# A change to a kernel

A Trainium2 kernel in raw Bass. Each change is traced through the code before it is run; then its result is given, and at the end why.

## The inputs

The reference program's inputs, by name, type and shape:

~~~text
x: float32 [8, 512, 32, 32]
L0_conv_Wq: float32 [512, 512]
L0_conv_bq: float32 [512]
L0_conv_Wk: float32 [512, 512]
L0_conv_bk: float32 [512]
L0_conv_Wv: float32 [512, 512]
L0_conv_bv: float32 [512]
L1_conv_weight: float32 [512, 512, 3, 3]
L1_conv_bias: float32 [512]
L1_conv_mask_weight: float32 [512]
L1_conv_filter: float32 [512, 1]
~~~

## The kernel

This version passes the check below. Parts that the changes do not touch are left out, as marked.

~~~python
from contextlib import ExitStack
import numpy as np
import concourse.bass as bass
from concourse import mybir
F32 = mybir.dt.float32
F16 = mybir.dt.float16
I32 = mybir.dt.int32
ALU = mybir.AluOpType
ACT = mybir.ActivationFunctionType
AX = mybir.AxisListType
P = 128
B, C, HW = 8, 512, 32
S = HW * HW
NC = C // P
HALF = 512
TOK = 128
# ... lines 17 to 20 left out
HPI = S // TOK
HPH = HALF // TOK
GRP = 16
WSCALE = 256.0
# ... lines 25 to 34 left out
PAIRS = B // 2
K8 = 2 * NC
PW = HW + 2
TJ = HW // 4
BLK = PW * (TJ + 1)
RK = 4 * BLK
NPOS = 6
U_AT = (0, 2, 3, 4, 5, 1)
VN = K8 * PW * TJ
B_Q, B_K, B_CONV, B_MASKW, B_FILT = 0, 4, 8, 12, 16
class Count:
# ... lines 46 to 52 left out
    def value(self):
        return self.n if self.i is None else self.i * self.per + self.n
# ... lines 55 to 60 left out
def ring_items(u, nxt, prev, v_units, stat):
# ... lines 62 to 67 left out
    if u in stat:
        at["d"].append(("stat", stat.index(u)))
    if prev and u == 2:
        at["d"].append(("den", 0))
    if prev == "direct":
        at["d"] = [x for x in at["d"] if x[0] != "den"]
    return at
# ... lines 75 to 99 stand in the diff
    x1 = nc.dram_tensor("x1_scratch", (B, C, S), F32, kind="Internal").ap()
    u_dram = nc.dram_tensor("u_scratch", (P, NPOS * 2, UQ * UC), F16, kind="Internal").ap()
    u_unit = u_dram.rearrange("p a (q n) -> q p a n", n=UC)
    x1_pair = x1.rearrange("(g i) (c p) s -> g c p i s", p=P, i=2)
# ... lines 104 to 107 left out
    with top:
        def sem(name):
            return top.enter_context(nc.semaphore(name))
# ... lines 111 to 113 left out
        prm = sb(top, "prm", [P, 20], F32)
# ... lines 115 to 136 left out
        s1 = {n: sem(n) for n in (
            "w_loaded0", "w_loaded1", "w_hi_done", "w_split", "x_loaded", "x_first0", "x_first1", "x_first2",
            "x_first3", "xr_loaded0", "xr_loaded1", "kb_clear", "fixed_set", "xn_ready", "xn_hi", "xn_split",
            "qk_ready", "qk_out", "qk_full", "qk_split", "qk_moved", "ring_full", "ring_free",
# ... lines 141 to 143 left out
        def statistics(dve, signal, step, cols):
            def chain(ins):
                ins.then_inc(signal, 1)
                step.n += 1
# ... lines 148 to 173 left out
        S2_MOM, S2_AGG, S2_DEV, S2_STEPS = stat_steps(K8)
        def root(signal, end, cols):
# ... lines 176 to 179 left out
            g.tensor_tensor(rs, v, fixed[:, 0, 0:cols], ALU.pow).then_inc(signal, 1)
# ... lines 181 to 185 left out
            g.tensor_tensor(t, t, fixed[:, 0, 0:cols], ALU.mult).then_inc(signal, 1)
            g.wait_ge(signal, done + 4)
            g.tensor_tensor(t, t, fixed[:, 1, 0:cols], ALU.add).then_inc(signal, 1)
# ... lines 189 to 191 left out
            g.tensor_tensor(nb, gmv[:, 0:cols, 0], rs, ALU.mult).then_inc(signal, 1)
            g.wait_ge(signal, done + 7)
            g.tensor_tensor(nb, nb, fixed[:, 2, 0:cols], ALU.mult).then_inc(signal, 1)
# ... lines 195 to 203 left out
        xn32 = sb(st1, "xn32", [P, HALF], F32)
# ... lines 205 to 209 left out
        qk32 = sb(st1, "qk32", [P, 2, HALF], F32)
        val, xr, k_a, q_a, k_b, q_b = ([] for _ in range(6))
        for half in range(2):
# ... lines 213 to 216 left out
            own = [(val, "val", [P, HPH, C], F32), (xr, "xr", [P, NC, HALF], F32)] + [
                (v, name, [P, SEG, HALF], F16) for v, name in ((k_a, "k_a"), (q_a, "q_a"), (k_b, "k_b"), (q_b, "q_b"))]
            for v, name, shape, dt in own if half == 0 else own[2:] + own[:2]:
# ... lines 220 to 231 left out
        PER_RING = HPI * (16 + 1 + 1) + 2 * HPH + 2
        def tokens(s):
            return s // HPH, slice((s % HPH) * TOK, (s % HPH + 1) * TOK)
        st1.close()
        st2 = top.enter_context(ExitStack())
        tile2 = [sb(st2, f"tile2_{n}", [P, 2, S], F32) for n in range(2)]
        r_mem = sb(st2, "r_mem", [P, K8 * RK + TJ + 1], F32)
        tab_mem = sb(st2, "tab_mem", [P, 2, K8, 4 * (TJ + 1)], F32)
# ... lines 240 to 248 left out
        m_sum = sb(st2, "m_sum", [P, 512], F32)
        m_dif = sb(st2, "m_dif", [P, 512], F32)
        y = sb(st2, "y", [P, NC, 4, 512], F32)
# ... lines 252 to 258 stand in the diff
        r_flat = r_mem[:, 0:K8 * RK].rearrange("p (q k n) -> p k q n", k=K8, q=4)
        r_row, r_left = (r_mem[:, lo:lo + K8 * RK].rearrange("p (r w) -> p r w", w=TJ + 1) for lo in (0, TJ))
        r_blk = r_mem[:, 0:K8 * RK].rearrange("p (b n) -> p b n", n=BLK)
        QR = K8 * PW
        d_of = [r_left[:, 3 * QR - 1:4 * QR - 1, 0:TJ]] + [r_row[:, q * QR:(q + 1) * QR, 0:TJ] for q in range(4)] \
            + [r_row[:, 0:QR, 1:TJ + 1]]
# ... lines 265 to 268 left out
        def v_rows(v):
            return v.rearrange("p (r w) -> p r w", w=TJ)
        s2 = {n: sem(n) for n in (
# ... lines 272 to 278 stand in the diff
            return s2[f"free{pos % 2}"]
        def freed(pair, pos, co):
# ... lines 281 to 285 left out
        def _(sp):
# ... lines 287 to 290 left out
            sp.dma_start(prm[:], chan).then_inc(s_const, 16)
# ... lines 292 to 299 left out
            def move_qk(which, t, half, first=False):
# ... lines 301 to 306 left out
                for e in range(2):
                    src = slice(e * D, (e + 1) * D)
                    for dst, p0 in hi_to:
                        sp.dma_start(dst[half][p0:p0 + D, e::2, :], qk_hi[src, which]).then_inc(s1["qk_moved"], 16)
                    dst, p0 = lo_to
                    sp.dma_start(dst[half][p0:p0 + D, e::2, :], qk_lo[src, which]).then_inc(s1["qk_moved"], 16)
# ... lines 313 to 337 left out
            def load_x(img, n):
# ... lines 339 to 341 left out
                    sp.wait_ge(s_stat, img * STAT_STEPS + NC * n)
                if n == 3:
                    sp.wait_ge(s1["xn_hi"], 8 * img + 4)
# ... lines 345 to 360 stand in the diff
                if n >= NU:
                    m = n - NU
                    if m % 3 == 2:
                        sp.wait_ge(s2["conv_full"], NC * (m // 3 + 1))
# ... lines 365 to 368 left out
            def slot(img, s, prev=True, nxt=True, more=True, ahead=True):
                t = img * 2 + s // HPH
                r = s % HPH
                unit = len(UNIT_SLOTS) * img + (UNIT_SLOTS.index(s) if s in UNIT_SLOTS else 0)
                if s - 1 in UNIT_SLOTS:
                    k = UNIT_SLOTS.index(s - 1)
# ... lines 375 to 377 left out
                if s == 3 and more and ahead:
                    load_x(img + 1, 3)
                if s == 3 and more and not ahead:
                    sp.wait_ge(s1["xn_hi"], 8 * (B - 1) + 4)
# ... lines 382 to 400 stand in the diff
                    move_qk(1, t + 1, 1 - s // HPH)
                if r == 1 and (s < HPH or more):
                    sp.wait_ge(s1["x1_stored"], 16 + 16 * t)
                    if s < HPH:
# ... lines 405 to 407 left out
                    sp.dma_start(xr[1 - s // HPH][:], src).then_inc(s1[f"xr_loaded{1 - s // HPH}"], 16)
                if prev:
                    send_sums(img * HPI + s - 1)
                if s == 0 and ahead:
# ... lines 412 to 416 left out
                if nxt:
                    send_shift(img * HPI + s + 1, (s + 1) % HPI)
# ... lines 419 to 426 stand in the diff
                        store_x1(t - 1, img - 1, 1)
                    else:
# ... lines 429 to 443 left out
            for s in range(1, HPI):
                slot(B - 2, s, ahead=False)
            slot(B - 1, 0, ahead=False)
# ... lines 447 to 454 left out
            sp.wait_ge(s1["scores_full"], 16 * B * HPI)
            sp.wait_ge(s1["x1_stored"], 16 + 16 * 2 * B)
# ... lines 457 to 463 stand in the diff
                    sp.wait_ge(s2[f"y_stored{co % 2}"], 16 * uses)
                sp.dma_start(res[co % 2][:], x1_pair[pair, co]).then_inc(s2[f"res_in{co % 2}"], 16)
            def store_out(pair, co):
                sp.wait_ge(s2["final_done"], NC * pair + co + 1)
                if pair == PAIRS - 1 and co >= 2:
                    sp.dma_start(out_pair[pair, co], tile2[co % 2][:]).then_inc(s2[f"tile_stored{co % 2}"], 16)
                else:
                    sp.dma_start(out_pair[pair, co], res[co % 2][:]).then_inc(s2[f"y_stored{co % 2}"], 16)
            for pair in range(PAIRS):
                for pos in range(NPOS):
                    for ky in range(3):
                        n = 3 * (NPOS * pair + pos) + ky + 3
                        if n < 3 * NPOS * PAIRS:
# ... lines 477 to 487 left out
                        if at == (4, 0):
                            load_res(pair, 0)
                            load_res(pair, 1)
                            if pair == PAIRS - 1:
                                load_res(pair, 2)
                                load_res(pair, 3)
                        if pair == 0 and at == (0, 0) or 0 < pair + 1 < PAIRS - 1 and at == (5, 1):
                            nxt = 1 if at == (0, 0) else pair + 2
                            load_tile(nxt, 0)
                            load_tile(nxt, 1)
                        if pair < PAIRS - 1:
                            if at in ((0, 1), (0, 2)):
                                load_tile(pair + 1, 1 + ky)
                            if at == (2, 2):
                                load_tile(pair + 1, 4)
                                load_tile(pair + 1, 5)
            for co in range(NC):
                store_out(PAIRS - 1, co)
            for b in range(2):
                sp.wait_ge(s2[f"y_stored{b}"], 16 * (2 * PAIRS - 1))
                sp.wait_ge(s2[f"tile_stored{b}"], 16)
        @block.tensor
        def _(pe):
# ... lines 511 to 522 left out
            def first_pair_stat(k):
                dst = take()
                pe.wait_ge(s2["stat2_step"], (S2_AGG, S2_DEV)[k])
# ... lines 526 to 595 left out
            def weigh(h, s, kc):
                if kc == 0:
                    pe.wait_ge(s1["pv_out"], h + 1)
                    pe.wait_ge(s1["value_out"], h + 1)
# ... lines 600 to 609 left out
            def slot(img, s, prev=True, nxt=True, more=True):
# ... lines 611 to 614 left out
                for u in range(UNITS):
# ... lines 616 to 632 left out
                    if u == 0 and nxt and r == 3:
                        pe.wait_ge(s1["qk_moved"], 192 * (t + 2))
# ... lines 635 to 659 left out
            pe.wait_ge(s1["qk_moved"], 192)
# ... lines 661 to 678 left out
            def group_sum(pair, k):
                pe.wait_ge(s2["stat2_step"], S2_STEPS * pair + (S2_AGG, S2_DEV)[k])
                pe.wait_ge(free_sem(k), freed(pair - 1, k, NC - 1))
                statistics_sum(pe, bank_at(k, NC - 1), k, K8).then_inc(s2["sum2_full"], 1)
# ... lines 683 to 692 left out
            def bank_wait(pair, pos, co):
# ... lines 694 to 700 left out
                if g == 1 and co == 0:
                    pe.wait_ge(s1["pv_out"], B * HPI + 1)
            for pair in range(PAIRS):
                for pos in range(NPOS):
                    g = NPOS * pair + pos
                    last = g == NPOS * PAIRS - 1
                    pe.wait_ge(s2["v_split"], g + 1)
                    for ky in range(3):
# ... lines 709 to 711 left out
                        for co in range(NC):
# ... lines 713 to 715 left out
                            if ky == 2:
                                mm.then_inc(s2["conv_full"], 1)
# ... lines 718 to 721 left out
                    for co in range(NC) if last else ():
# ... lines 723 to 725 left out
                        mm.then_inc(s2["conv_full"], 1)
        @block.scalar
        def _(act):
            def normed(img, half, c, first=False):
# ... lines 730 to 745 left out
            def qk_evacuate(t, which, j, first=False):
# ... lines 747 to 750 left out
                act.activation(qk32[:, j % 2], src[:], ACT.Identity, bias=prm[:, col:col + 1],
                               scale=1.0 / WSCALE).then_inc(s1["qk_full"], 1)
                if j == 0 and not first:
                    act.wait_ge(s1["qk_moved"], 192 * t)
                act.activation(qk_hi[:, which, j], src[:], ACT.Identity, bias=prm[:, col:col + 1],
                               scale=1.0 / WSCALE).then_inc(s1["qk_out"], 1)
# ... lines 757 to 763 left out
            def evacuate_pv(h):
                act.wait_ge(s1["pv_done"], 8 + 16 * (h + 1))
                act.wait_ge(s1["o_done"], h + 1)
                act.activation(pv_sb[:], pv_bank[:], ACT.Copy).then_inc(s1["pv_out"], 1)
            def unit_first(q):
                act.wait_ge(s1["u_in"], 16 * q + 16)
                act.activation(u_g[:], u_g[:], ACT.Copy, scale=WSCALE).then_inc(s1["u_act"], 1)
# ... lines 771 to 779 left out
            def unit_third(q):
                act.wait_ge(s1["u_out2"], 16 * q + 16)
                act.wait_ge(s1["u_pool"], 9 + 9 * q + 8)
# ... lines 783 to 796 stand in the diff
                if g >= NV:
                    act.wait_ge(s2["conv_full"], NC * (g - NV + 1))
                act.activation(v_ring2[g % NV][:, 0], v32[:], ACT.Copy).then_inc(s2["v_cast"], 1)
            def evacuate_first(pair, pos, co):
                g = NPOS * pair + pos
                act.wait_ge(s2["conv_full"], NC * g + co + 1)
                if pair > 0:
                    act.wait_ge(s2["final_done"], NC * (pair - 1) + co + 1)
                act.activation(y[:, co, pos], bank_at(pos, co)[:], ACT.Copy,
                               scale=(1.0 / 1024, -1.0 / 1536, 0.0, 1.0 / 6144)[pos]).then_inc(free_sem(pos), 1)
            def slot(img, s, prev=True, more=True):
                h = img * HPI + s
                t = img * 2 + s // HPH
                r = s % HPH
                for u in range(UNITS):
# ... lines 812 to 816 left out
                    if r < 2 and u % 2 and (s < HPH or more) and (prev or s):
                        qk_evacuate(t + 1, r, u // 2)
                    if s in (2, 6) and more and u % 2:
                        normed(img + 1, s // HPH, u // 2)
                    if s in UNIT_SLOTS:
                        q = len(UNIT_SLOTS) * img + UNIT_SLOTS.index(s)
# ... lines 823 to 827 left out
                            unit_third(q)
                    if not more:
                        if (s, u) == TAIL_NORM[0]:
# ... lines 831 to 844 stand in the diff
            act.sem_inc(s1["exp_done"], 4)
            act.sem_inc(s1["qk_out"], 1)
            act.sem_inc(s1["pv_out"], 1)
# ... lines 848 to 850 left out
            act.activation(w_hi[:, 1].rearrange("p c n -> p (c n)"), stage[:, 0].rearrange("p c n -> p (c n)"),
                           ACT.Copy, scale=WSCALE).then_inc(s1["w_hi_done"], 1)
            act.wait_ge(s_const, 48)
            for c in range(NC):
                normed(0, 0, c, first=True)
# ... lines 856 to 858 left out
            for c in range(NC):
                normed(0, 1, c, first=True)
# ... lines 861 to 875 left out
            for pair in range(PAIRS):
                more = pair < PAIRS - 1
                g = NPOS * pair
# ... lines 879 to 883 left out
                    evacuate_first(pair, 1, co)
                cast_v(g + 5)
# ... lines 886 to 892 stand in the diff
                if more:
                    for n in range(K8):
# ... lines 895 to 898 left out
        def _(pool):
            def add_tile(h, s, kc):
# ... lines 901 to 904 left out
                nc.gpsimd.tensor_tensor(acc, in0, prob[:, (2 * kc + 1) % 8], ALU.add).then_inc(s1["sum1"], 1)
            def divide(h):
                pool.wait_ge(s1["pv_out"], 1 + h + 1)
                pool.wait_ge(s1["recip_in"], 32 * (h + 1))
                nc.gpsimd.tensor_tensor(den_sb[:], pv_sb[:], den_sb[:], ALU.mult).then_inc(s1["o_done"], 1)
            def residual(h, s):
# ... lines 911 to 913 left out
                nc.gpsimd.tensor_tensor(xr[half][:, :, tok], xr[half][:, :, tok], o_v, ALU.add)\
                    .then_inc(s1["resid_done"], 1)
            def unit_first(q):
# ... lines 917 to 919 left out
                nc.gpsimd.tensor_tensor(u_t[:, 0], u_g[:, 0], u_g[:, 1], ALU.add).then_inc(s1["u_pool"], 1)
                pool.wait_ge(s1["u_pool"], 9 * q + 9 + 2)
                nc.gpsimd.tensor_tensor(u_t[:, 1], u_t[:, 0], u_g[:, 2], ALU.subtract).then_inc(s1["u_pool"], 1)
                nc.gpsimd.tensor_tensor(u_t[:, 0], u_t[:, 0], u_g[:, 2], ALU.add).then_inc(s1["u_pool"], 1)
            def unit_second(q):
# ... lines 925 to 927 left out
                nc.gpsimd.tensor_tensor(u_g[:, 0], u_g[:, 0], u_g[:, 1], ALU.add).then_inc(s1["u_pool"], 1)
                pool.wait_ge(s1["u_pool"], 9 * q + 9 + 6)
                nc.gpsimd.tensor_tensor(u_t[:, 1], u_g[:, 0], u_g[:, 2], ALU.subtract).then_inc(s1["u_pool"], 1)
                nc.gpsimd.tensor_tensor(u_t[:, 0], u_g[:, 0], u_g[:, 2], ALU.add).then_inc(s1["u_pool"], 1)
            def unit_third(q):
                pool.wait_ge(s1["u_act"], 6 * q + 6)
                nc.gpsimd.tensor_tensor(u_w[2][:, :, 1], u_t[:], u_w[2][:, :, 0], ALU.subtract)\
                    .then_inc(s1["u_pool"], 1)
# ... lines 936 to 949 stand in the diff
                    .then_inc(s2["mask_out"], 1)
            def slot(img, s, prev=True, more=True):
# ... lines 952 to 968 stand in the diff
                        divide(h - 1)
                    if u == 7 and prev:
                        if s % HPH == 1:
                            pool.wait_ge(s1[f"xr_loaded{s // HPH}"], 16 * (img + 1))
                        residual(h - 1, (s - 1) % HPI)
                    if s in UNIT_SLOTS:
                        q = len(UNIT_SLOTS) * img + UNIT_SLOTS.index(s)
# ... lines 976 to 978 left out
                            unit_second(q)
                        if u == 7:
# ... lines 981 to 987 stand in the diff
            pool.wait_ge(s1["fixed_set"], 3)
            for v in (k_b[0], q_b[0]):
# ... lines 990 to 1010 left out
            for pair in range(1, PAIRS):
                root(s2["stat2_step"], S2_STEPS * (pair + 1), K8)
# ... lines 1013 to 1015 left out
        def _(dve):
# ... lines 1017 to 1025 left out
            moments2, aggregate2, centre2, finish2 = statistics(dve, s2["stat2_step"], step2, K8)
            def split_norm(img, half, c, first=False):
                src = psum_acc[:, c // 2, c % 2] if first else xn32[:]
# ... lines 1029 to 1039 left out
            def add_tile(h, s, kc):
# ... lines 1041 to 1044 left out
                dve.tensor_tensor(acc, in0, prob[:, (2 * kc) % 8], ALU.add).then_inc(s1["sum0"], 1)
# ... lines 1046 to 1062 left out
            def value_item(h, half, g):
                src = item()
                dve.scalar_tensor_tensor(out=val[half][:, g], in0=src[:], scalar=1.0 / WSCALE, in1=bv_row[:],
                                         op0=ALU.mult, op1=ALU.add).then_inc(s1["value_out"], 1)
                dve.wait_ge(s1["value_out"], h + 1)
# ... lines 1068 to 1091 left out
            def chain(ins):
                ins.then_inc(s2["mask_step"], 1)
                mstep.n += 1
# ... lines 1095 to 1110 stand in the diff
                dve.sem_inc(s2["tile_summed"], 1)
                own = slice(2 * c, 2 * c + 2)
                chain(dve.tensor_tensor(raw_w, raw, cst[:, C_ROWI + 1:C_ROWI + 1 + HW].unsqueeze(1).unsqueeze(1)
                                        .broadcast_to([P, 2, 2, HW]), ALU.mult))
                chain(dve.tensor_reduce(mxy[:, 2, own], raw[:, 0], AX.X, ALU.add))
                sync()
                chain(dve.tensor_reduce(mxy[:, 0:2, own], raw_w, AX.X, ALU.add))
            def tile_sums(pair, c):
                row_sums(pair, c)
                for i in range(2):
                    column_sums(pair, c, i)
                weigh_sums(pair, c)
            def group_sum(pair, k):
                dve.wait_ge(s2["sum2_full"], 2 * (pair - 1) + k + 1)
                (centre2, finish2)[k](bank_at(k, NC - 1), s2["sum2_free"])
# ... lines 1126 to 1129 left out
            def centres(pair):
                dve.wait_ge(s2["stat2_step"], S2_STEPS * (pair + 1))
                sync()
                chain(dve.tensor_tensor(mxy[:, 0:3], mxy[:, 0:3], rstd[:].unsqueeze(1).broadcast_to([P, 3, K8]), ALU.mult))
                sync()
                for a, n in ((0, HW * (HW + 1) // 2 * HW), (1, HW * (HW + 1) // 2 * HW), (2, S)):
                    chain(dve.scalar_tensor_tensor(out=mxy[:, a], in0=nbias[:], scalar=float(n), in1=mxy[:, a],
                                                   op0=ALU.mult, op1=ALU.add))
                sync()
                chain(dve.tensor_scalar(mxy[:, 2], mxy[:, 2], 1e-9, None, ALU.max))
                sync()
                chain(dve.reciprocal(mxy[:, 3], mxy[:, 2]))
                sync()
                for a in range(2):
                    chain(dve.tensor_tensor(mxy[:, a], mxy[:, a], mxy[:, 3], ALU.mult))
                sync()
                chain(dve.tensor_scalar(mxy[:, 0:2], mxy[:, 0:2], 1.0, float(HW), ALU.max, ALU.min))
                sync()
                chain(dve.tensor_scalar(mxy[:, 0:2], mxy[:, 0:2], ROUND, ROUND, ALU.add, ALU.subtract))
                sync()
                chain(dve.tensor_scalar(mxy[:, 0:2], mxy[:, 0:2], 2.0 / (HW - 1), -1.0 - 2.0 / (HW - 1),
                                        ALU.mult, ALU.add))
                sync()
            def make_tables(pair):
                if pair == 0:
                    dve.wait_ge(s1["qk_moved"], 192 * 2 * B)
                sync()
                chain(dve.tensor_tensor(wrow, table(C_ROWP, PW), over(mxy[:, 0], PW), ALU.subtract))
                chain(dve.tensor_tensor(wcol, table(C_COLP, 4 * (TJ + 1)), over(mxy[:, 1], 4 * (TJ + 1)),
                                        ALU.subtract))
                sync()
                for w in (wrow, wcol):
                    chain(dve.scalar_tensor_tensor(out=w, in0=w, scalar=-1.0, in1=w,
                                                   op0=ALU.mult, op1=ALU.max))
                sync()
                for w, n in ((wrow, PW), (wcol, 4 * (TJ + 1))):
                    w4 = w.rearrange("p (c i) w -> p c i w", i=2)
                    chain(dve.tensor_tensor(w4, w4, mwf[:].unsqueeze(2).unsqueeze(3).broadcast_to([P, NC, 2, n]),
                                            ALU.mult))
                sync()
                chain(dve.tensor_scalar(wrow, wrow, -1.0, 1.0, ALU.mult, ALU.add))
                sync()
                dve.sem_inc(s2["tables"], 1)
# ... lines 1173 to 1179 stand in the diff
                ins.then_inc(s2["v_step"], 1)
                vstep.n += 1
            def blend(out, a, f, b):
                return dve.scalar_tensor_tensor(out=v_rows(out), in0=a, scalar=f, in1=b, op0=ALU.mult, op1=ALU.add)
            def make_v(pair, pos):
                g = NPOS * pair + pos
# ... lines 1186 to 1205 left out
                elif pos in (1, 2):
                    ins = dve.tensor_tensor(v32[:], t_a[:], t_b[:], (ALU.add, ALU.subtract)[pos - 1])
# ... lines 1208 to 1210 left out
            def split_v(pair, pos):
                g = NPOS * pair + pos
                v = v_ring2[g % NV]
                dve.wait_ge(s2["v_cast"], g + 1)
                dve.wait_ge(s2["v_made"], g + 1)
                dve.tensor_tensor(v[:, 1], v32[:], v[:, 0], ALU.subtract).then_inc(s2["v_split"], 1)
            def y_chain(ins):
                ins.then_inc(s2["y_step"], 1)
                ystep.n += 1
            def y_sync():
                dve.wait_ge(s2["y_step"], ystep.n)
            def add_m(out, m, f, other):
                return dve.scalar_tensor_tensor(out=out, in0=m, scalar=f, in1=other, op0=ALU.mult, op1=ALU.add)
            def evacuate(pair, pos, co):
                dve.wait_ge(s2["conv_full"], NC * (NPOS * pair + pos) + co + 1)
                m = bank_at(pos, co)[:]
                y0, y1, y2, y3 = (y[:, co, k] for k in range(4))
                if pos == 2:
                    dve.wait_ge(free_sem(1), freed(pair, 1, co))
                    y_chain(add_m(y2, m, -1.0 / 1536, y1))
                    add_m(y1, m, 1.0 / 1536, y1).then_inc(free_sem(2), 1)
                    dve.wait_ge(free_sem(0), freed(pair, 0, co))
                    y_sync()
                    y_chain(dve.tensor_tensor(y0, y0, y2, ALU.add))
                elif pos == 4:
                    dve.wait_ge(free_sem(3), freed(pair, 3, co))
                    y_sync()
                    y_chain(add_m(m_sum[:], m, 1.0 / 6144, y3))
                    step_sum = ystep.n
                    add_m(m_dif[:], m, -1.0 / 6144, y3).then_inc(free_sem(4), 1)
                    dve.wait_ge(s2["y_step"], step_sum)
                    dve.wait_ge(free_sem(2), freed(pair, 2, co))
                    y_chain(dve.tensor_tensor(y0, y0, m_sum[:], ALU.add))
                    y_chain(add_m(y2, m_sum[:], 4.0, y2))
                    dve.wait_ge(free_sem(4), freed(pair, 4, co))
                    y_chain(add_m(y3, m_dif[:], 8.0, y1))
                    y_chain(add_m(y1, m_dif[:], 2.0, y1))
# ... lines 1248 to 1256 stand in the diff
                                         scalar=prm[:, B_CONV + co:B_CONV + co + 1], in1=v,
                                         op0=ALU.add, op1=ALU.add).then_inc(s2["final_done"], 1)
            def slot(img, s, prev=True, nxt=True, more=True, ahead=True):
                h = img * HPI + s
                t = img * 2 + s // HPH
                r = s % HPH
                proj = r < 3 and (s < HPH or more)
                for u in range(UNITS):
# ... lines 1265 to 1268 left out
                    for place in "abcd":
                        if place == "c":
                            if s in (2, 6) and more and u in (2, 4, 6):
                                split_norm(img + 1, s // HPH, u // 2 - 1)
                            if s in (3, 7) and more and u == 0:
                                split_norm(img + 1, s // HPH, 3)
# ... lines 1275 to 1280 left out
                        if place == "d" and u in (1, 2) and (s == 0 and ahead or s == 1 and more):
# ... lines 1282 to 1285 left out
                        for kind, a in items[place]:
                            if kind == "max":
                                max_item(h + 1, a)
                            elif kind == "value":
                                value_item(4 * (t + 1) + a, 1 - s // HPH, a)
# ... lines 1291 to 1299 left out
                    if s < HPH or more:
# ... lines 1301 to 1307 left out
                        if r == 2 and u == 0:
                            split_qk(t + 1, 1, 3)
                    if u == 4 and prev:
# ... lines 1311 to 1351 stand in the diff
            for v in (k_b[1], q_b[1]):
                dve.memset(words(v)[D:P], 0.0).then_inc(s1["kb_clear"], 1)
            for c in range(NC):
# ... lines 1355 to 1361 left out
            for n, k in enumerate((1, 0, 2)):
# ... lines 1363 to 1366 left out
                if n:
                    dve.tensor_scalar(hi, src, WSCALE, None, ALU.mult).then_inc(s1["w_hi_done"], 1)
                dve.wait_ge(s1["w_hi_done"], n + 1)
                dve.scalar_tensor_tensor(out=lo, in0=src, scalar=WSCALE, in1=hi,
# ... lines 1371 to 1378 left out
            for g in range(HPH):
# ... lines 1380 to 1403 left out
            for pair in range(PAIRS):
# ... lines 1405 to 1412 left out
                if more:
                    for i in range(2):
                        tile_moments(pair + 1, 0, i)
                split_v(pair, 3)
                if more:
                    tile_sums(pair + 1, 0)
                    for i in range(2):
                        tile_moments(pair + 1, 1, i)
                    tile_sums(pair + 1, 1)
                if pair > 0:
                    final(pair - 1, 2)
                    final(pair - 1, 3)
                make_v(pair, 4)
                if more:
                    for c in (2, 3):
                        for i in range(2):
                            tile_moments(pair + 1, c, i)
                    aggregate2()
                split_v(pair, 4)
# ... lines 1432 to 1435 left out
                split_v(pair, 5)
# ... lines 1437 to 1439 left out
                for co in range(NC):
                    evacuate(pair, 2, co)
# ... lines 1442 to 1447 left out
                for co in range(NC):
                    evacuate(pair, 4, co)
                    if co == 0 and more:
                        split_v(pair + 1, 0)
                        make_v(pair + 1, 1)
                if more:
# ... lines 1454 to 1461 stand in the diff
    c[:, C_ID:C_ID + P] = np.eye(P)
    c[:, C_GRP:C_GRP + P] = np.kron(np.eye(P // GRP), np.full((GRP, GRP), 1.0 / GRP))
    c[:, C_ONE:C_ONE + D] = 1.0
    lin = np.linspace(-1.0, 1.0, HW)
    c[:, C_ROWI + 1:C_ROWI + 1 + HW] = np.arange(1, HW + 1)
    c[:, C_ROWP + 1:C_ROWP + 1 + HW] = lin
    for q in range(4):
        lo = q * (TJ + 1)
        c[:, C_COLI + lo:C_COLI + lo + TJ] = np.arange(1, HW + 1)[q::4]
        c[:, C_COLP + lo:C_COLP + lo + TJ] = lin[q::4]
    return c
def kernel(**inputs):
# ... lines 1474 to 1497 left out
    return r.results[0]["out"].reshape(B, C, HW, HW)
~~~

## The check

Each version is built for the chip and then run in the instruction-level simulator with its race detector on. The run must end, and the outputs must be finite and agree with the reference within bounds. A version can fail by a data race, a semaphore race, a deadlock, NaN or inf, wrong values, a read of memory that it has not written, or a refusal by the build. The simulator fills memory that was never written with NaN and refuses most reads of bytes that still belong to an earlier tile.

## Change 1, to the kernel above

~~~diff
--- before.py
+++ after.py
@@ -75,25 +75,28 @@
 def stat_units(s, more):
     if more:
         return (4, 6) if s == 1 else ()
-    return (2, 4) if s == 3 else ()
+    return (4, 6) if s == 2 else ()
 DIRECT = HPH + 1
 def den_direct(s, more):
     return not more and s >= HPI - DIRECT
-NORM_ORDER = (4, 5, 6, 7, 0, 1, 2, 3)
-TAIL_TILE = {(-4, 1): (0, "mean 0"), (-4, 3): (0, "mean 1"), (-4, 5): (0, "rows"), (-4, 6): (0, "cols 0"), (-4, 7): (0, "cols 1"),
-             (0, 1): (1, "mean 0"), (0, 3): (1, "mean 1"), (0, 5): (1, "rows"), (0, 6): (1, "cols 0"), (0, 7): (1, "cols 1"),
-             (1, 3): (2, "mean 0"), (1, 5): (2, "mean 1"), (1, 6): (2, "rows"), (1, 7): (2, "cols 0"), (2, 3): (2, "cols 1"),
-             (2, 5): (3, "mean 0"), (2, 7): (3, "mean 1"), (3, 2): (3, "rows"), (3, 4): (3, "cols 0"), (3, 6): (3, "cols 1")}
-TAIL_NORM = ((3, 6), (4, 0), (4, 2), (4, 4), (4, 6), (5, 0), (5, 2), (5, 4))
-TAIL_MASK_OUT = ((4, 3), (4, 4), (4, 6), (5, 0), (5, 1), (5, 2), (5, 4), (5, 6))
-TAIL_MASK = ((4, 4), (4, 6), (4, 7), (5, 0), (5, 2), (5, 4), (5, 6), (5, 7))
-TAIL_RELU = ((5, 0), (5, 2), (5, 4), (5, 6), (5, 6), (6, 0), (6, 0), (6, 2))
-def tile_home(pair, c):
-    return int(c == 3) if pair == 0 else c % 2
+def norm_order(pair):
+    return (4, 5, 6, 7, 0, 1, 2, 3) if pair else (6, 7, 4, 5, 2, 3, 0, 1)
+TAIL_TILE = {(-4, 1): (0, "mean 0"), (-4, 3): (0, "mean 1"), (-4, 5): (0, "rows"), (-4, 6): (0, "cols 0"), (-4, 7): (0, "cols 1, last"),
+             (-3, 2): (1, "mean 0"), (-3, 3): (1, "mean 1"), (-3, 5): (1, "rows"), (-3, 6): (1, "cols 0"), (-3, 7): (1, "cols 1, last"),
+             (0, 0): (2, "mean 0"), (0, 1): (2, "mean 1"), (0, 3): (2, "cols 0"), (0, 5): (2, "cols 1"), (0, 6): (2, "rows, last"),
+             (1, 1): (3, "mean 0"), (1, 3): (3, "mean 1"), (1, 5): (3, "cols 0"), (1, 6): (3, "rows"), (2, 6): (3, "cols 1, last")}
+TAIL_NORM = ((3, 2), (3, 4), (3, 6), (4, 0), (4, 2), (4, 4), (4, 6), (5, 0))
+TAIL_MASK_OUT = ((3, 5), (3, 6), (4, 0), (4, 2), (4, 4), (4, 6), (5, 0), (5, 2))
+TAIL_MASK = ((3, 6), (3, 7), (4, 2), (4, 4), (4, 6), (4, 7), (5, 2), (5, 4))
+TAIL_RELU = ((4, 0), (4, 0), (4, 4), (4, 6), (5, 0), (5, 0), (5, 4), (5, 6))
+def tile_home(pair, c, again):
+    if pair == 0:
+        return 1 - c % 2 if again else 0
+    return c % 2
 def tile_loads(pair, c, again):
     if pair == 0:
-        return ((4, 2, 3, 1) if again else (1, 2, 3, 1))[c]
-    return (3 * pair + 1, 3 * pair - 1)[c % 2] + (3 if again and c < 2 else c // 2 + 1)
+        return ((2, 5, 1, 4) if again else (1, 2, 3, 4))[c]
+    return (3 * pair + 2, 3 * pair - 1)[c % 2] + (3 if again and c < 2 else c // 2 + 1)
 def build(nc, x, wqT, wkT, wvT, chan, bv, wcu, const, out):
     x_img = x.rearrange("b (c p) s -> b p c s", p=P)
     out_img = out.rearrange("b (c p) s -> b p c s", p=P)
@@ -252,7 +255,7 @@
         res = [sb(st2, f"res{n}", [P, 2, S], F32) for n in range(2)]
         raw2 = sb(st2, "raw2", [P, 512], F32)
         def raw_sums(pair, c):
-            own = raw2[:] if pair else qk32[:, 0] if c == 3 else xn32[:]
+            own = raw2[:] if pair else xn32[:]
             return (own[:, k * 4 * HW:(k + 1) * 4 * HW].rearrange("p (a i n) -> p a i n", a=2, i=2) for k in range(2))
         NV, NU = len(v_ring2), len(u_slab)
         r_k = r_mem[:, 0:K8 * RK].rearrange("p (q k h w) -> p k q h w", k=K8, q=4, h=PW)
@@ -272,7 +275,7 @@
             "u_loaded0", "u_loaded1", "u_loaded2", "u_loaded3", "u_used", "tile_in0", "tile_in1", "stat2_step",
             "tile_summed", "sum2_full", "sum2_free", "pad_clear", "mask_step", "tables", "r_normed", "mask_out", "mask_used",
             "relu_done", "v_step", "v_made", "v_cast", "v_split", "conv_full", "free0", "free1", "y_step",
-            "final_done", "res_in0", "res_in1", "y_stored0", "y_stored1", "tile_stored0", "tile_stored1")}
+            "final_done", "res_in0", "res_in1", "res_last0", "res_last1", "y_stored0", "y_stored1", "tile_stored0", "tile_stored1")}
         def bank_at(pos, co):
             return bank[4 * (pos % 2) + co]
         def free_sem(pos):
@@ -345,16 +348,18 @@
                 half = n % 2
                 sp.dma_start(xs[:], x_img[img][:, :, half * HALF:(half + 1) * HALF]).then_inc(s1["x_loaded"], 16)
             def load_tile(pair, n):
-                c, again = n % NC, n >= NC
+                again = n >= NC
+                c = (n % NC) if pair or not again else (2, 1, 0)[n - NC]
                 if n < 2 and pair > 0:
                     sp.wait_ge(s2["r_normed"], K8 * (pair - 1) + 2 * (n + 3))
-                before = (None, 0, 1, None, 2, 3)[n] if pair == 0 else n - 2
-                if before is not None and before >= 0:
-                    sp.wait_ge(s2["stat2_step"], S2_STEPS * pair + 4 * (before + 1))
-                    sp.wait_ge(s2["tile_summed"], NC * pair + before + 1)
-                if again:
-                    sp.wait_ge(s2["r_normed"], K8 * pair + 2 * (n - 3))
-                home = c % 2 if again else tile_home(pair, c)
+                summed = (0, 1, 2, 3, 0, 4, 0)[n] if pair == 0 else n - 1
+                if summed > 0:
+                    sp.wait_ge(s2["stat2_step"], S2_STEPS * pair + 4 * summed)
+                    sp.wait_ge(s2["tile_summed"], NC * pair + summed)
+                normed = 2 * (n - NC + (pair > 0))
+                if again and normed > 0:
+                    sp.wait_ge(s2["r_normed"], K8 * pair + normed)
+                home = tile_home(pair, c, again)
                 sp.dma_start(tile2[home][:], x1_pair[pair, c]).then_inc(s2[f"tile_in{home}"], 16)
             def load_slab(n):
                 at, ky = U_AT[n // 3 % NPOS], n % 3
@@ -382,19 +387,21 @@
                     sp.wait_ge(s1["x1_stored"], 16 + 16 * 4)
                     load_tile(0, 0)
                 if s == 5 and more and not ahead:
-                    sp.wait_ge(s2["stat2_step"], 4)
-                    sp.wait_ge(s2["tile_summed"], 1)
+                    load_tile(0, 1)
+                if s == 6 and more and not ahead:
+                    sp.wait_ge(s2["stat2_step"], 8)
+                    sp.wait_ge(s2["tile_summed"], 2)
                     load_x(img + 1, 3)
                 if s == 7 and more and ahead:
                     load_x(img + 2, 0)
                 if s == 7 and more and not ahead:
                     sp.wait_ge(s1["xn_hi"], 8 * B)
-                    load_tile(0, 1)
+                    load_tile(0, 2)
                 if s == 2 and not more:
                     sp.wait_ge(s1["qk_out"], 1 + 16 * B)
-                    load_tile(0, 3)
+                    load_tile(0, 4)
                 if s == 4 and not more:
-                    load_tile(0, 4)
+                    load_tile(0, 6)
                 if r == 1 and (s < HPH or more):
                     move_qk(0, t + 1, 1 - s // HPH)
                 if r == 2 and (s < HPH or more):
@@ -419,8 +426,8 @@
                 if s in UNIT_SLOTS:
                     store_unit(unit, 1)
                 if s == 0 and not ahead:
-                    load_tile(0, 2)
-                if s == 4 and not more:
+                    load_tile(0, 3)
+                if s == 3 and not more:
                     load_tile(0, 5)
                 if r == 0 and prev:
                     if s == 0:
@@ -457,7 +464,7 @@
             def load_res(pair, co):
                 if pair == PAIRS - 1 and co >= 2:
                     sp.wait_ge(s2["r_normed"], K8 * pair + 2 * (co + 1))
-                    sp.dma_start(tile2[co % 2][:], x1_pair[pair, co]).then_inc(s2[f"res_in{co % 2}"], 16)
+                    sp.dma_start(tile2[co % 2][:], x1_pair[pair, co]).then_inc(s2[f"res_last{co % 2}"], 16)
                     return
                 uses = 2 * pair + co // 2
                 if uses > 0:
@@ -783,14 +790,15 @@
                 act.activation(u_w[2][:, :, 0], u_t[:], ACT.Copy).then_inc(s1["u_act"], 1)
             def norm_tile(pair, n):
                 c, i = n // 2, n % 2
-                act.wait_ge(s2[f"tile_in{c % 2}"], 16 * tile_loads(pair, c, True))
+                home = tile_home(pair, c, True)
+                act.wait_ge(s2[f"tile_in{home}"], 16 * tile_loads(pair, c, True))
                 act.activation(r_k[:, n, :, 1:HW + 1, 0:TJ].rearrange("p q h w -> p h w q"),
-                               tile2[c % 2][:, i].rearrange("p (h w q) -> p h w q", h=HW, q=4),
+                               tile2[home][:, i].rearrange("p (h w q) -> p h w q", h=HW, q=4),
                                ACT.Identity, bias=nbias[:, n:n + 1], scale=rstd[:, n:n + 1])\
                     .then_inc(s2["r_normed"], 1)
             def relu(pair, n):
                 act.wait_ge(s2["mask_used"], K8 * pair + n + 1)
-                v = r_flat[:, NORM_ORDER[n]]
+                v = r_flat[:, norm_order(pair)[n]]
                 act.activation(v, v, ACT.Relu).then_inc(s2["relu_done"], 1)
             def cast_v(g):
                 act.wait_ge(s2["v_made"], g + 1)
@@ -831,14 +839,14 @@
                             act.wait_ge(s2["stat2_step"], S2_STEPS)
                             act.wait_ge(s2["pad_clear"], 3)
                         if (s, u) in TAIL_NORM:
-                            norm_tile(0, NORM_ORDER[TAIL_NORM.index((s, u))])
+                            norm_tile(0, norm_order(0)[TAIL_NORM.index((s, u))])
                         for n in range(K8):
                             if TAIL_RELU[n] == (s, u):
                                 relu(0, n)
-                        if s == 6 and u == 6:
+                        if s == 6 and u == 0:
                             act.wait_ge(s1["x1_stored"], 16 + 16 * (2 * B - 1))
                             cast_v(0)
-                        if s == 7 and u == 3:
+                        if s == 7 and u == 1:
                             for n in range(3):
                                 act.wait_ge(s1[f"u_out{n}"], 16 + 16 * UQ)
                             cast_v(1)
@@ -886,7 +894,7 @@
                 if more:
                     act.wait_ge(s2["stat2_step"], S2_STEPS * (pair + 2))
                     act.wait_ge(s2["v_made"], g + 6)
-                    for n in NORM_ORDER:
+                    for n in norm_order(pair + 1):
                         norm_tile(pair + 1, n)
                 for co in range(NC):
                     evacuate_first(pair, 3, co)
@@ -936,14 +944,13 @@
             def mask_tile(pair, n):
                 if n == 0:
                     pool.wait_ge(s2["tables"], pair + 1)
-                    if pair == 0:
-                        pool.wait_ge(s1["pv_out"], 1 + B * HPI - HPH)
-                    else:
+                    if pair > 0:
                         pool.wait_ge(s2["v_made"], NPOS * pair)
-                if n >= 2:
-                    pool.wait_ge(s2["mask_used"], K8 * pair + n - 1)
+                free = n if pair == 0 else n - 1
+                if free >= 1:
+                    pool.wait_ge(s2["mask_used"], K8 * pair + free)
                 wide = [P, 4, PW, TJ + 1]
-                k = NORM_ORDER[n]
+                k = norm_order(pair)[n]
                 nc.gpsimd.tensor_tensor(
                     mask_v[n % 2].rearrange("p q (h w) -> p q h w", h=PW), wrow[:, k].unsqueeze(1).unsqueeze(3).broadcast_to(wide),
                     wcol[:, k].rearrange("p (q w) -> p q w", q=4).unsqueeze(2).broadcast_to(wide), ALU.subtract)\
@@ -952,17 +959,18 @@
                 h = img * HPI + s
                 for u in range(UNITS):
                     if not more:
-                        if s == 3 and u == 3:
-                            pool.wait_ge(s1["qk_moved"], 192 * 2 * B)
-                            pool.wait_ge(s1["value_out"], B * HPI)
-                            pool.wait_ge(s2["mask_step"], 6 * (NC - 1))
-                            nc.gpsimd.memset(r_row[:, :, TJ:TJ + 1], 0.0).then_inc(s2["pad_clear"], 1)
-                            nc.gpsimd.memset(r_blk[:, :, 0:TJ], 0.0).then_inc(s2["pad_clear"], 1)
-                            nc.gpsimd.memset(r_blk[:, :, BLK - TJ - 1:BLK - 1], 0.0).then_inc(s2["pad_clear"], 1)
                         if (s, u) in TAIL_MASK_OUT:
                             mask_tile(0, TAIL_MASK_OUT.index((s, u)))
                     if u == 0 and prev and not den_direct(s - 1, more):
                         add_tile(h - 1, (s - 1) % HPI, SEG - 1)
+                    if not more:
+                        if s == 3 and u == 0:
+                            pool.wait_ge(s1["qk_moved"], 192 * 2 * B)
+                            pool.wait_ge(s1["value_out"], B * HPI)
+                            pool.wait_ge(s2["mask_step"], 6 * NC)
+                            nc.gpsimd.memset(r_row[:, :, TJ:TJ + 1], 0.0).then_inc(s2["pad_clear"], 1)
+                            nc.gpsimd.memset(r_blk[:, :, 0:TJ], 0.0).then_inc(s2["pad_clear"], 1)
+                            nc.gpsimd.memset(r_blk[:, :, BLK - TJ - 1:BLK - 1], 0.0).then_inc(s2["pad_clear"], 1)
                     if u >= 2 and not den_direct(s, more):
                         add_tile(h, s, u - 1)
                     if u == 6 and prev:
@@ -981,7 +989,7 @@
                             unit_third(q)
                     if s == 1 and u == 6 and more:
                         root(s_stat, (img + 2) * STAT_STEPS, NC)
-                    if s == 3 and u == 4 and not more:
+                    if s == 2 and u == 7 and not more:
                         root(s2["stat2_step"], S2_STEPS, K8)
             for k, value in enumerate((-0.5, 1.5, -1.0)):
                 nc.gpsimd.memset(fixed[:, k], value).then_inc(s1["fixed_set"], 1)
@@ -1095,16 +1103,16 @@
             def sync():
                 dve.wait_ge(s2["mask_step"], mstep.n)
             def tile_moments(pair, c, i):
-                home = tile_home(pair, c)
+                home = tile_home(pair, c, False)
                 dve.wait_ge(s2[f"tile_in{home}"], 16 * tile_loads(pair, c, False))
                 for half in range(2):
                     moments2(2 * c + i, half, tile2[home][:, i, half * HALF:(half + 1) * HALF])
             def row_sums(pair, c):
                 raw, _ = raw_sums(pair, c)
-                chain(dve.tensor_reduce(raw[:, 0], tile2[tile_home(pair, c)][:].rearrange("p i (h w) -> p i h w", w=HW), AX.X, ALU.add))
+                chain(dve.tensor_reduce(raw[:, 0], tile2[tile_home(pair, c, False)][:].rearrange("p i (h w) -> p i h w", w=HW), AX.X, ALU.add))
             def column_sums(pair, c, i):
                 raw, _ = raw_sums(pair, c)
-                chain(dve.tensor_reduce(raw[:, 1, i], tile2[tile_home(pair, c)][:, i].rearrange("p (h w) -> p w h", w=HW), AX.X, ALU.add))
+                chain(dve.tensor_reduce(raw[:, 1, i], tile2[tile_home(pair, c, False)][:, i].rearrange("p (h w) -> p w h", w=HW), AX.X, ALU.add))
             def weigh_sums(pair, c):
                 raw, raw_w = raw_sums(pair, c)
                 sync()
@@ -1173,7 +1181,7 @@
             def mask_tile(pair, n):
                 dve.wait_ge(s2["mask_out"], K8 * pair + n + 1)
                 dve.wait_ge(s2["r_normed"], K8 * pair + n + 1)
-                v = r_flat[:, NORM_ORDER[n]]
+                v = r_flat[:, norm_order(pair)[n]]
                 dve.scalar_tensor_tensor(out=v, in0=mask_v[n % 2], scalar=-1.0, in1=v,
                                          op0=ALU.max, op1=ALU.mult).then_inc(s2["mask_used"], 1)
             def v_chain(ins):
@@ -1248,9 +1256,25 @@
                 else:
                     dve.wait_ge(s2["y_step"], ystep.n)
                     add_m(y3, m, 1.0 / WSCALE, y3).then_inc(free_sem(5), 1)
+            def prepare_last(co):
+                own = (res, tile2)[co // 2][co % 2]
+                v = own[:].rearrange("p i (n k) -> p (i n) k", k=4)
+                if co < 2:
+                    dve.wait_ge(s2[f"res_in{co}"], 16 * (2 * PAIRS - 1))
+                else:
+                    dve.wait_ge(s2[f"res_last{co % 2}"], 16)
+                y_sync()
+                y_chain(dve.scalar_tensor_tensor(out=v, in0=y[:, co].rearrange("p k n -> p n k"),
+                                                 scalar=prm[:, B_CONV + co:B_CONV + co + 1], in1=v,
+                                                 op0=ALU.add, op1=ALU.add))
+            def finish_last(co):
+                own = (res, tile2)[co // 2][co % 2]
+                v = own[:].rearrange("p i (n k) -> p (i n) k", k=4)[:, :, 3]
+                dve.wait_ge(s2["conv_full"], NC * (NPOS * PAIRS - 1) + co + 1)
+                y_sync()
+                add_m(v, bank_at(NPOS - 1, co)[:], 1.0 / WSCALE, v).then_inc(s2["final_done"], 1)
             def final(pair, co):
-                own = tile2[co % 2] if pair == PAIRS - 1 and co >= 2 else res[co % 2]
-                v = own[:].rearrange("p i (n k) -> p (i n) k", k=4)
+                v = res[co % 2][:].rearrange("p i (n k) -> p (i n) k", k=4)
                 dve.wait_ge(free_sem(5), freed(pair, 5, co))
                 dve.wait_ge(s2[f"res_in{co % 2}"], 16 * (2 * pair + co // 2 + 1))
                 dve.scalar_tensor_tensor(out=v, in0=y[:, co].rearrange("p k n -> p n k"),
@@ -1311,41 +1335,41 @@
                         invert_sums(h - 1)
                     if not more or s == 0 and not ahead:
                         tail(s, u)
-                    if s == 4 and more and not ahead:
-                        tail(-4, u)
+                    if s in (4, 5) and more and not ahead:
+                        tail(s - HPI, u)
             def tail(s, u):
                 if (s, u) in TAIL_TILE:
                     c, part = TAIL_TILE[s, u]
-                    if part == "rows":
+                    if part.startswith("rows"):
                         row_sums(0, c)
                     elif part.startswith("cols"):
-                        column_sums(0, c, int(part[-1]))
-                        if part == "cols 1":
-                            weigh_sums(0, c)
+                        column_sums(0, c, int(part[5]))
                     else:
-                        tile_moments(0, c, int(part[-1]))
-                if (s, u) == (3, 0):
+                        tile_moments(0, c, int(part[5]))
+                    if part.endswith("last"):
+                        weigh_sums(0, c)
+                if (s, u) == (2, 3):
                     aggregate2()
-                if (s, u) == (3, 7):
+                if (s, u) == (3, 1):
                     chain(dve.tensor_scalar(mwf[:], prm[:, B_FILT:B_FILT + NC], 1.0, None, ALU.is_equal))
                     sync()
                     chain(dve.tensor_tensor(mwf[:], mwf[:], prm[:, B_MASKW:B_MASKW + NC], ALU.mult))
-                if (s, u) == (4, 0):
+                if (s, u) == (3, 2):
                     centres(0)
-                if (s, u) == (4, 2):
+                if (s, u) == (3, 4):
                     make_tables(0)
                 if (s, u) in TAIL_MASK:
                     mask_tile(0, TAIL_MASK.index((s, u)))
-                if (s, u) == (6, 4):
+                if (s, u) == (5, 6):
                     dve.wait_ge(s1["x1_stored"], 16 + 16 * (2 * B - 1))
                     make_v(0, 0)
-                if (s, u) == (7, 0):
+                if (s, u) == (6, 2):
                     split_v(0, 0)
-                if (s, u) == (7, 1):
+                if (s, u) == (6, 6):
                     make_v(0, 1)
+                if (s, u) == (7, 2):
+                    split_v(0, 1)
                 if (s, u) == (7, 4):
-                    split_v(0, 1)
-                if (s, u) == (7, 5):
                     make_v(0, 2)
             for name, credit in (("ring_free", 2), ("sum0", 7), ("o_done", 1), ("qk_split", 2), ("xn_split", 2)):
                 dve.sem_inc(s1[name], credit)
@@ -1454,8 +1478,9 @@
                     split_v(pair + 1, 1)
                     make_v(pair + 1, 2)
             for co in range(NC):
-                evacuate(PAIRS - 1, 5, co)
-                final(PAIRS - 1, co)
+                prepare_last(co)
+            for co in range(NC):
+                finish_last(co)
 _INS = ["x", "wqT", "wkT", "wvT", "chan", "bv", "wcu", "const"]
 def constants(np):
     c = np.zeros((P, C_END), np.float32)
~~~

### Trace

1. The diff, in order.
- `stat_units`: the tail group sums move to s == 2, units 4 and 6. `norm_order` replaces `NORM_ORDER`; the TAIL tables move earlier; `tile_home` and `tile_loads` are renumbered.
- `raw_sums`: pair 0 always uses `xn32`, no longer `qk32[:, 0]` for c == 3.
- New semaphores `res_last0` and `res_last1`.
- `load_tile`: new order, homes and waits. The SP slots issue n = 0..6.
- `load_res`: signals `res_last`. `norm_tile` and `relu` take new homes and order. `cast_v` moves earlier.
- Pool `mask_tile`: the `pv_out` wait goes and `free` is new. Pad clears move to (3,0), `root` to (2,7).
- DVE: `prepare_last` and `finish_last`; the `tail` points move.

2. Do the load counts match? Pair 0, n = 0..3: home 0, counts 1..4. n = 4 is c = 2 in home 1 (count 1), n = 5 is c = 1 in home 0 (count 5), n = 6 is c = 0 in home 1 (count 2). `((2, 5, 1, 4) if again ...)` agrees, and c = 3 stays in home 0 from load 4. Pair 1: c = 0 waits for 3+2+1 = 6, c = 1 for 3-1+1 = 3, c = 0 again for 8; the issues give 6, 3, 8. Pair 2 starts at 9 and the last pair at 12, which also fit. Counts closed.

3. Can a load overwrite a tile still in use? n = 5 needs `summed` = 4 (`stat2_step` 16, `tile_summed` 4) and `r_normed` 2, so both norms of c = 3 are done. n = 6 needs `r_normed` 4, so c = 2 is done. n = 4 keeps the `qk_out` wait that stood before the former first load of `tile2[1]`. For pair 1, n = 0 waits for `r_normed` 6 (c = 1 was in home 0) and n = 1 for 8. In later pairs n = 2 waits for tile 0, and n = 4 for tiles 0..2 plus two norms of c = 2. These lines close the overwrites.

4. Does `load_x(img + 1, 3)` still come after the early tiles? It moves to s == 6 behind `stat2_step` 8 and `tile_summed` 2; tiles 0 and 1 are processed by DVE in slots 4 and 5 through `tail(s - HPI, u)`. Load 2 follows the `xn_hi` 8*B wait. In slot order `xn32` is done being a scratch for tiles 0 and 1 before Act's s == 6 norms rewrite it, which these waits alone do not show. Act waits longer there, but the printed DVE work of slot 5 does not need that norm. No cycle is visible.

5. Is tile 3's scratch clear of the pad memsets? Each tile makes six `mask_step` increments: one row reduce, two column reduces, three in `weigh_sums`. The old wait of 18 covered three tiles; the new `6 * NC` = 24 covers all four. The last chain is at (2,6), the memsets at (3,0). Column sums before row sums write disjoint parts of `raw`, and `weigh_sums` syncs first. Closed.

6. Statistics order: moments of tile 3 at (1,1) and (1,3), `aggregate2` at (2,3), stat items at (2,4) and (2,6), `root` at (2,7), `centres` at (3,2), tables at (3,4). Pool's pad wait needs `qk_moved` and `value_out`; projections run for r < 3, so slot 2 supplies both. `first_pair_stat` waits for `S2_AGG`, reached one unit earlier. The ring order where values and stats share slot 2 is in left-out lines; the printed helper appends stat under one place. No cycle shown.

7. Norm and mask schedule. Norm 0 at (3,2), norm 1 at (3,4), norms 2..7 at (3,6), (4,0), (4,2), (4,4), (4,6), (5,0). Mask out 0 at (3,5), used at (3,6); out 1 at (3,6) waits `mask_used` 1; out 2 at (4,0) waits 2, given at (3,7); out 7 at (5,2) waits 7, given at (5,2). Relus 0 and 1 at (4,0) need used 1 and 2. All counts are reachable, and two buffers with `free = n` cannot collide with each other.

8. What did the removed wait guard? It was `pool.wait_ge(s1["pv_out"], 1 + B * HPI - HPH)` = 61. With one credit from `act.sem_inc(s1["pv_out"], 1)`, 61 means `evacuate_pv(59)`, the last head of the final image's first half (slot 3), whose `act.wait_ge(s1["pv_done"], ...)` follows its matmuls. The new first mask is at (3,5), inside that slot. What else orders Pool after head 59? The last `divide` Pool ran is `divide(57)` in slot 2, needing `pv_out` 59. `tables`, from DVE (3,4), depends on statistics and `qk_moved`. `mask_used` 1 depends on `r_normed` and `mask_out`. None of these waits on the end of the weighing of head 59.

9. Is the memory of `mask_v` live then? Its allocation is left out. Printed facts: `st1.close()` precedes the stage-2 allocations, so they reuse stage-1 bytes. `tile2` takes 16 KiB and `r_mem` (8*1224+9)*4 = 39204 bytes, `tab_mem` 2304. The two masks need 2*1224*4 = 9792 bytes. In stage 1 `val` half 0 (8 KiB) follows `qk32` directly in the printed list, then `xr` half 0; `make_v(0, 0)` waits for `x1_stored` of half 0, which fits the V buffers over `xr[0]`. A mask between `tab_mem` and those buffers would fall on `val[0]`. `value_item` writes `val[half][:, g]`, one 2 KiB block per head, so head 59 uses block 3. Mask 1, written at (3,6), could reach that block while PE still reads it for slot 3. The stricter `free = n` orders mask 1 after mask 0's use, but that does not reach PE's last weighing of head 59. The Trainium skill's architecture page says engines run in parallel and synchronise only through semaphores, so position in the slots proves nothing.

10. The last pair: `res_in` reaches 7 = 2*PAIRS-1 for co < 2, `res_last` 16 for the others. `prepare_last` adds y, bias and residual; `finish_last` waits for `conv_full` 4*23+co+1 and `y_sync`, then adds the bank to column 3, the [P,512] shape matching. Every store waits for `final_done`. The values agree with the old final, and only one operand is in PSUM. Closed.

11. V timing: `make_v(0, 0)` at (5,6), cast (6,0), split (6,2), then 1 at (6,6), (7,1), (7,2), each with its own waits. No fault found.

12. Weighing: loads, counts and tables close. One access lost its ordering, the early write of `mask_v` against the first half's last value weighing. The address is in left-out lines, but the old wait and the printed sizes point to `val[0]`. The forecast is a race between Pool's mask write and PE's reads, with a pass possible if that memory is already dead.

Verdict before the run: it fails with a data race (chance of passing: 42 in 100).

### Result

The version passed the check. It also gave the right result on a Trainium2 chip.

## Why change 1 passed

A near version failed with a semaphore race:

~~~text
SemaphoreRace: DVE (I-17906) waits for semaphore $178 res_in0 >= 112, which can be met by SP (I-1121) (incremented it to 112) and also by SP (I-1125) (incremented it to 128): on hardware the wait may pass after either.
~~~

From that version to this one:

~~~diff
--- before.py
+++ after.py
@@ -276,5 +276,5 @@
             "tile_summed", "sum2_full", "sum2_free", "pad_clear", "mask_step", "tables", "r_normed", "mask_out", "mask_used",
             "relu_done", "v_step", "v_made", "v_cast", "v_split", "conv_full", "free0", "free1", "y_step",
-            "final_done", "res_in0", "res_in1", "y_stored0", "y_stored1", "tile_stored0", "tile_stored1")}
+            "final_done", "res_in0", "res_in1", "res_last0", "res_last1", "y_stored0", "y_stored1", "tile_stored0", "tile_stored1")}
         def bank_at(pos, co):
             return bank[4 * (pos % 2) + co]
@@ -465,5 +465,5 @@
                 if pair == PAIRS - 1 and co >= 2:
                     sp.wait_ge(s2["r_normed"], K8 * pair + 2 * (co + 1))
-                    sp.dma_start(tile2[co % 2][:], x1_pair[pair, co]).then_inc(s2[f"res_in{co % 2}"], 16)
+                    sp.dma_start(tile2[co % 2][:], x1_pair[pair, co]).then_inc(s2[f"res_last{co % 2}"], 16)
                     return
                 uses = 2 * pair + co // 2
@@ -1260,5 +1260,8 @@
                 own = (res, tile2)[co // 2][co % 2]
                 v = own[:].rearrange("p i (n k) -> p (i n) k", k=4)
-                dve.wait_ge(s2[f"res_in{co % 2}"], 16 * (2 * (PAIRS - 1) + co // 2 + 1))
+                if co < 2:
+                    dve.wait_ge(s2[f"res_in{co}"], 16 * (2 * PAIRS - 1))
+                else:
+                    dve.wait_ge(s2[f"res_last{co % 2}"], 16)
                 y_sync()
                 y_chain(dve.scalar_tensor_tensor(out=v, in0=y[:, co].rearrange("p k n -> p n k"),
~~~

`res_in0` is the tight place. PAIRS is 4, so `res[0]` is loaded seven times and reaches 7 × 16 = 112. In the near version `load_res` for co 2 of the last pair also incremented `res_in0`, to 128. That load waits only for `r_normed`; nothing ordered its increment after DVE's wait for 112, nor after the increments that this wait counted. The message names exactly this: the wait "can be met" by the increment to 112 or to 128. The rule is the checker's, from the message.

The lines that differ close it. `then_inc(s2[f"res_last{co % 2}"], 16)` moves the tile2 load to its own semaphore, so `res_in0` ends at `16 * (2 * PAIRS - 1)` and `res_last0` has one increment of 16.

The kernel before the change also had both loads on `res_in0`. There `evacuate(PAIRS - 1, 5, co)` waited for the last `conv_full` before `final`. `prepare_last` waits before that point. What kept the old wait free of the race is not shown. The DMA page says completion is not FIFO per issuing engine. The page also warns that two DMAs in flight on one semaphore can fill each other's count, so the near fault could give partly landed data on a chip (not run).

The trace in hindsight. Step 9 went wrong, and step 12 and the verdict rest on it. Step 8 rightly read the removed `pool.wait_ge(s1["pv_out"], 1 + B * HPI - HPH)` as head 59. Step 9 then assumed where `mask_v` lies. No printed line places `mask_v`. `value_item(4 * (t + 1) + a, 1 - s // HPH, a)` gives h = 59 with g = 3 when t + 1 is 14, and `weigh` waits for `value_out` at h + 1, so tying block 3 to head 59 was sound. A wait that is gone is a question, not a finding, until the reused bytes are shown, and the printed lines show none. The passed run found no race there.

Step 10 recounted 7 and 16 correctly and closed on the values. It did not ask which increments can meet each wait, though `load_res` and `prepare_last` print the whole answer: `res_in0` ends at 112, so only the `res[0]` loads can meet that wait.

To carry over. When a wait on a DMA semaphore moves earlier, check that each later load's increment on the same semaphore is ordered after the wait or after the increments that the wait counts. Do not call a removed wait a race over reused bytes until printed lines show that the two accesses share bytes.
